# A change to a kernel

A Trainium2 kernel in raw Bass. Each change is traced through the code before it is run; then its result is given, and at the end why.

## The inputs

From the reference program:

~~~python
kernel_name = 'mk_decoder_postln_d1_seqx_r4_000eb5'
~~~

The reference program's inputs, by name, type and shape:

~~~text
x: float32 [1, 2048, 256]
ctx_1024: float32 [1, 1601, 256]
L0_attn_Wq: float32 [256, 512]
L0_attn_Wk: float32 [256, 512]
L0_attn_Wv: float32 [256, 512]
L0_attn_Wo: float32 [512, 256]
L0_attn_bo: float32 [256]
L0_xattn_Wq: float32 [256, 256]
L0_xattn_bq: float32 [256]
L0_xattn_Wk: float32 [256, 256]
L0_xattn_bk: float32 [256]
L0_xattn_Wv: float32 [256, 256]
L0_xattn_bv: float32 [256]
L0_xattn_Wo: float32 [256, 256]
L0_xattn_bo: float32 [256]
L0_ffn_gate_w: float32 [16, 256]
L0_ffn_w1: float32 [16, 128, 256]
L0_ffn_w3: float32 [16, 128, 256]
L0_ffn_w2: float32 [16, 256, 128]
L0_ffn_sw1: float32 [128, 256]
L0_ffn_sw3: float32 [128, 256]
L0_ffn_sw2: float32 [256, 128]
~~~

## The kernel

This version passes the check below. Parts that the changes do not touch are left out, as marked.

~~~python
from contextlib import ExitStack
import concourse.bass as bass
from concourse import mybir
F32 = mybir.dt.float32
BF16 = mybir.dt.bfloat16
F32R = mybir.dt.float32r
I32 = mybir.dt.int32
U32 = mybir.dt.uint32
ALU = mybir.AluOpType
ACT = mybir.ActivationFunctionType
X = mybir.AxisListType.X
XY = mybir.AxisListType.XY
P = 128
SEQ, DIM = 2048, 256
KEYS = 1601
TILES = SEQ // P
CHUNK = 512
CHUNKS = SEQ // CHUNK
TPC = CHUNK // P
DK = DIM // P
S_HEADS, S_DH = 8, 64
S_HID = S_HEADS * S_DH
SF = S_HID // P
S_SCALE = S_DH ** -0.5
C_HEADS, C_DH = 16, 16
C_SCALE = C_DH ** -0.5
GROUP = 4
GROUPS = C_HEADS // GROUP
KT = -(-KEYS // P)
LASTK = KEYS - (KT - 1) * P
VW = P // GROUP
SPLIT = 3
LEVELS = 2
SROWS = SPLIT * C_DH
# ... lines 35 to 37 left out
SIDES = 2
HALF = P // SIDES
PAIRS = GROUP // SIDES
MAIN = KEYS // CHUNK
REST = -(-(KEYS - MAIN * CHUNK) // 2) * 2
PIECES = MAIN + 1
# ... lines 44 to 51 stand in the diff
MOVE_DEN_AT = 7
DEN = CHUNK * GROUP // P
EXPERTS, HID, TOPK = 16, 128, 4
FFN = EXPERTS + 1
W_PARTS = DK + 1
GATE_FIRST = (CHUNKS - 1) * TPC
EPS = 1e-5
BATCHES = 2
TOKEN_TILES = (GATE_FIRST, TILES - GATE_FIRST)
FIRST_TOKEN = (0, GATE_FIRST)
# ... lines 62 to 66 left out
STAGE_BATCH = (0, 0, 0, 1)
# ... lines 68 to 70 left out
STAGE_HALF = tuple(n // 2 for n in STAGE_TILES)
# ... lines 72 to 88 left out
def krows(kt):
    return P if kt < KT - 1 else LASTK
# ... lines 91 to 95 left out
def decoder_layer(nc, a, out):
    with ExitStack() as ctx:
        def sb(name, shape, dt=F32):
            return ctx.enter_context(nc.sbuf_tensor(name, shape, dt))
        def sem(name):
            return ctx.enter_context(nc.semaphore(name))
# ... lines 102 to 111 left out
        def bank(n, w=1):
            return psum[:, n * CHUNK:(n + w) * CHUNK]
        NUM_BANK = 3
        x_rows = sb("x_rows", [P, TILES, ROW])
        x_sb = x_rows[:, :, 0:DIM]
# ... lines 117 to 119 left out
        ident = sb("ident", [P, P])
        half_neg = sb("half_neg", [P, TPC])
        stats = sb("stats", [P, TPC, 6])
        meanvar = sb("meanvar", [P, TPC, 2])
        var_eps = sb("var_eps", [P, TPC])
        rstd = sb("rstd", [P, TPC])
        bq_c = sb("bq_c", [P, DK])
# ... lines 127 to 133 left out
        bo_row, bv_row, boc_row = rows[:, 0, :], rows[:, 1, :], rows[:, 2, :]
# ... lines 135 to 145 left out
        before = sb("before", [P, P], F32R)
# ... lines 147 to 152 left out
        KW, VALS = C_HEADS // SIDES * KEYS, KT * C_HEADS * VW
        region1 = as_written.enter_context(nc.sbuf_tensor("region1", [P, KW + VALS], F32))
        ekT = region1[:, 0:SF * SEQ].rearrange("p (f n) -> p f n", f=SF)
        xk = region1[:, SF * SEQ:SF * SEQ + DK * S_HID].rearrange("p (k n) -> p k n", k=DK)
        vals = region1[:, KW:KW + VALS].rearrange("p (g t h w) -> p g t h w", g=GROUPS, t=KT, h=GROUP)
        region2 = as_written.enter_context(nc.sbuf_tensor("region2", [P, (3 * GROUP + 4 * PAIRS) * CHUNK], F32))
        def r2(at, n):
            return region2[:, at:at + n]
        ek = r2(0, TILES * CHUNK).rearrange("p (t n) -> p t n", t=TILES)
# ... lines 162 to 171 stand in the diff
        as_written.close()
        for_experts = ExitStack()
        w_all = for_experts.enter_context(
            nc.sbuf_tensor("w_all", [P, (EXPERTS + W_GAP) * W_PARTS, DIM], F32))
        sums = for_experts.enter_context(nc.sbuf_tensor("sums", [P, TILES, DIM], F32))
        given = for_experts.enter_context(nc.sbuf_tensor("given", [P, G_SLOTS, TOPK, DIM], F32))
        for_experts.close()
        kstack = sb("kstack", [P, C_HEADS // SIDES, KEYS], F32R)
        sb("place_of_vals_and_prob", [P, VALS + 3 * GROUP * CHUNK])
        qstack = sb("qstack", [P, 4, PAIRS, CHUNK], F32R)
        in_attention = ExitStack()
        xT = in_attention.enter_context(nc.sbuf_tensor("xT", [P, DK, SEQ], F32))
        region3 = in_attention.enter_context(nc.sbuf_tensor("region3", [P, R3], F32))
        def r3(at, n):
            return region3[:, at:at + n]
        wq_s, wk_s, wv_s = (r3(1024 * n, 1024).rearrange("p (k n) -> p k n", k=DK) for n in range(3))
        wo_s = r3(3072, 1024).rearrange("p (f n) -> p f n", f=SF)
        fold = r3(4096, 1024).rearrange("p (f n) -> p f n", f=SF)
# ... lines 190 to 195 stand in the diff
        den_c = sb("den_c", [P, DK, CHUNK])
        x2T = sb("x2T", [P, DK, CHUNK])
        w_shared = sb("w_shared", [P, W_PARTS, DIM])
        x_in = sb("x_in", [P, X_SLOTS, ROW])
        xT_in = sb("xT_in", [P, 3, DIM])
# ... lines 201 to 204 left out
        y_out = sb("y_out", [P, Y_SLOTS, DIM])
# ... lines 206 to 220 left out
        kc_ready, kc_copied, k_split, k_written, k_stacked, vc_ready, vc_copied, vals_ready, ones_written = sems(
            "kc_ready", "kc_copied", "k_split", "k_written", "k_stacked", "vc_ready", "vc_copied", "vals_ready",
            "ones_written")
        zeros_written, k_cleared, q_cleared = sems("zeros_written", "k_cleared", "q_cleared")
        (q_ready, q_centred, q_exp, qn_ready, qT_ready, qT_copied, y_ready, y_read, b_var, b_rstd,
         x1_ready, x1T_ready, x1T_copied, qp_ready, qf_copied, q_split, q_written) = sems(
# ... lines 227 to 229 left out
        q_stacked = sems(*(f"q_stacked{g}" for g in range(GROUPS)))
# ... lines 231 to 238 left out
        cleared_rows, sorted_cleared, x1_biased = sems("cleared_rows", "sorted_cleared", "x1_biased")
# ... lines 240 to 258 left out
        CHUNK_STEPS = GROUPS * KT
# ... lines 260 to 263 left out
        for c in range(CHUNKS - 1):
            first = CHUNK_STEPS * (c + 1)
# ... lines 266 to 277 left out
        for step in range(STEPS):
            STEP_SLOT.append(STEP_SLOT[-1] + GROUP + (step in EXTRA))
        def slot(s, j):
            return STEP_SLOT[s] + j
        LAST_GROUP = KT * (CHUNKS * GROUPS - 1)
        WIDE_FROM = STEP_SLOT[LAST_GROUP]
        WIDE_RING = tuple((WIDE_FROM + k) % 3 for k in range(3)) + (4, 5, 6, 7)
        assert units_until(LAST_GROUP - 3) == CHUNKS * GROUPS * UNITS
# ... lines 286 to 288 left out
            return bank(WIDE_RING[(n - WIDE_FROM) % len(WIDE_RING)])
        def emptied(s, j):
            return slot(s, j) + 1
        def extra_slot(what, arg):
# ... lines 293 to 299 stand in the diff
        for i in range(-AHEAD, len(WORK) + BEHIND):
            if i in LAST:
                IN_TURN.append(LAST[i])
            if i + AHEAD < len(WORK):
# ... lines 304 to 311 left out
        SCATTER_AT = {37 + 2 * k: divmod(k, TPC) for k in range(TOPK * TPC)}
        SORT_AT = {}
        for stage, first, pace in ((0, 114, 2), (1, 166, 1.5), (2, 196, 0.75)):
# ... lines 315 to 334 left out
        def _(sp):
            for n in range(CHUNKS):
                sp.dma_start(xT[:, :, n * CHUNK:(n + 1) * CHUNK],
                             a["xT"][:, n * CHUNK:(n + 1) * CHUNK].rearrange("(k p) n -> p k n", p=P)).then_inc(ld_xT[n], 16)
            sp.dma_start(ctxT, a["ctxT"].rearrange("(k p) n -> p k n", p=P)).then_inc(ld_ctx, 16)
            sp.dma_start(wk_c, a["L0_xattn_Wk"].rearrange("(k p) n -> p k n", p=P)).then_inc(ld_ctx, 16)
            sp.dma_start(x_sb[:, :, :], a["x"].rearrange("(t p) n -> p t n", p=P)).then_inc(ld_x, 16)
# ... lines 342 to 345 left out
            for row, name in ((bo_row, "L0_attn_bo"), (bv_row, "L0_xattn_bv"), (boc_row, "L0_xattn_bo")):
                sp.dma_start(row[:, :], a[name].rearrange("(a n) -> a n", a=1).broadcast_to([P, DIM])).then_inc(ld_bias, 16)
            sp.dma_start(bq_c[:, :], a["bq2"]).then_inc(ld_bias, 16)
# ... lines 349 to 357 left out
            for side in range(SIDES):
                sp.dma_start(kstack[HALF * side + SROWS:HALF * side + MROW, :, :].bitcast(F32).rearrange("r h n -> r (h n)"),
                             zeros_d.rearrange("(o a) b -> o (a b)", o=1)[:, 0:KW].broadcast_to([MROW - SROWS, KW])
                             ).then_inc(k_cleared, 16)
                row = HALF * side + MROW
                sp.dma_start(kstack[row:row + 1, :, :].bitcast(F32).rearrange("o h n -> o (h n)"),
                             ones_d.rearrange("(o a) b -> o (a b)", o=1)[:, 0:KW]).then_inc(k_stacked, 16)
            for f in range(DK):
                sp.wait_ge(k_split, f + 1)
                for k in range(LEVELS):
                    sp.dma_start(kparts_d[k, f * P:(f + 1) * P, :], kpart[:, k, f].bitcast(F32)).then_inc(k_written, 16)
# ... lines 369 to 398 left out
            def stack_max(G):
                sp.wait_ge(neg_ready, G + 1)
                if G >= 2:
                    sp.wait_ge(max_stacked, 16 * SIDES * (G - 1))
                sp.dma_start(max_d[G % 2].rearrange("w (a q) -> a w q", q=VW), negT[:, G % 2, :]).then_inc(max_written, 16)
                sp.wait_ge(max_written, 16 * (G + 1))
                for side in range(SIDES):
                    row = HALF * side + MROW
                    sp.dma_start(
                        qstack[row:row + 1, buffer(G), :, :].bitcast(F32).rearrange("o p n -> o (p n)"),
                        max_d[G % 2].rearrange("(o s w) n -> o s (w n)", o=2, s=SIDES)[0:1, side]).then_inc(max_stacked, 16)
            def move_num(G):
                c, g = divmod(G, GROUPS)
                k, first = divmod(g * GROUP * C_DH, P)
# ... lines 413 to 419 left out
                for h in range(GROUP):
                    sp.dma_start(num_c[first + C_DH * h:first + C_DH * (h + 1), k, :],
                                 numT[VW * h:VW * h + C_DH, :]).then_inc(num_moved, 16)
            def move_den(G):
                k, first = divmod(G % GROUPS * GROUP * C_DH, P)
# ... lines 425 to 433 left out
            for c in range(CHUNKS):
                sp.wait_ge(q_split, c + 1)
                sp.dma_start(qparts_d[:, :, c * CHUNK:(c + 1) * CHUNK].rearrange("k (f p) n -> p (k f) n", p=P),
                             qpart.bitcast(F32).rearrange("p k (f n) -> p (k f) n", f=DK)).then_inc(q_written, 16)
                if c == 0:
                    sp.wait_ge(q_written, 16)
# ... lines 440 to 456 left out
            def load_tile(i):
                kind, v = WORK[i]
                if kind == "expert":
                    b = int(v >= FIRST_SLOT[1])
                    if v in FIRST_SLOT:
                        for stage in range(STAGES):
                            if STAGE_BATCH[stage] == b:
                                for half in range(2):
                                    sp.wait_ge(scattered[stage][half], 16 * TOPK * STAGE_HALF[stage])
# ... lines 466 to 477 left out
                at = (t - FIRST_TOKEN[b]) * P * TOPK
                sp.dma_start(given[:, t % G_SLOTS, :, :],
                             given_d[b][at:at + P * TOPK, :].rearrange("(p j) n -> p j n", j=TOPK)
                             ).then_inc(ld_given[t % G_SLOTS], 16)
# ... lines 482 to 489 stand in the diff
                    stack_queries(G + 3)
                if kt == MOVE_NUM_AT and G >= 1:
                    move_num(G - 1)
                if kt == MOVE_DEN_AT and G >= 1:
                    move_den(G - 1)
                if kt == STACK_MAX_AT and G + 1 < CHUNKS * GROUPS:
                    stack_max(G + 1)
# ... lines 497 to 500 left out
                if s == KT + 6:
# ... lines 502 to 505 left out
                if s in LOADS_AT:
                    e = LOADS_AT[s]
                    if e < BELOW:
                        sp.wait_ge(ring_full, emptied(KT * G - 1, GROUP - 1))
                    else:
                        sp.wait_ge(pv_done, KT * (CHUNKS * GROUPS - 2))
# ... lines 512 to 530 left out
        def _(pool):
            k = [0]
            def link(ins):
                k[0] += 1
                ins.then_inc(pool_step, 1)
                pool.wait_ge(pool_step, k[0])
            pool.memset(context, 0.0).then_inc(zeros_ready, 1)
# ... lines 538 to 561 left out
            pool.memset(region1[:, KW:KW + VALS].rearrange("p (n w) -> p n w", w=VW)[:, :, C_DH:VW], 1.0).then_inc(zeros_ready, 1)
            for t in range(TILES):
                pool.tensor_tensor(x_sb[:, t, :], x_sb[:, t, :], bo_row[:, :], ALU.add).then_inc(x_biased, 1)
            def inverse_deviation(var, done, t, w):
                pool.wait_ge(var, t + 1)
                at = t % TPC if w == 1 else 0
                pool.tensor_tensor(rstd[:, at:at + w], var_eps[:, at:at + w], half_neg[:, 0:w],
                                   ALU.pow).then_inc(done, 1)
            def mark(stage, half, j):
                n = STAGE_HALF[stage]
                at = STAGE_FIRST[stage] + half * n
                first = at - FIRST_TOKEN[STAGE_BATCH[stage]]
                if j >= 1:
                    pool.wait_ge(scattered[stage][half], 16 * j * n)
# ... lines 576 to 578 left out
            def scatter(stage, half, t, j):
                pool.indirect_dma_start(out=sorted_d[STAGE_BATCH[stage]][:, :],
                                        out_offset=bass.IndirectOffsetOnAxis(ap=slots[:, t, j:j + 1], axis=0),
                                        in_=x_rows[:, t, :], in_offset=None).then_inc(scattered[stage][half], 16)
            def sort_row(stage, j, t):
                half, first = divmod(t, STAGE_HALF[stage])
# ... lines 585 to 587 left out
                if first == 0:
                    mark(stage, half, j)
                scatter(stage, half, STAGE_FIRST[stage] + t, j)
            def give(i):
                kind, v = WORK[i]
                if kind == "expert":
                    pool.wait_ge(y_copied, v + 1)
                    pool.indirect_dma_start(
                        out=given_d[int(v >= FIRST_SLOT[1])][:, :],
                        out_offset=bass.IndirectOffsetOnAxis(
                            ap=x_in[:, v % X_SLOTS, DIM:DIM + 1].bitcast(I32), axis=0),
                        in_=y_out[:, v % Y_SLOTS, :], in_offset=None).then_inc(y_stored[v % Y_SLOTS], 16)
            def inverse_variance(t):
# ... lines 601 to 619 stand in the diff
                      base=TOKEN_TILES[0] * P * TOPK, channel_multiplier=1).then_inc(cleared_rows, 2)
            def divide(c, k):
                pool.wait_ge(den_moved, 16 * (GROUPS * c + GROUPS // DK * (k + 1)))
                pool.wait_ge(num_moved, 16 * GROUP * (GROUPS * c + GROUPS // DK * (k + 1)))
                if c >= 1 and k == 0:
                    pool.wait_ge(ring_full, extra_slot("proj", (c - 1, TPC - 1)) + 1)
                pool.tensor_tensor(attnT[:, k, :], num_c[:, k, :], den_c[:, k, :], ALU.mult).then_inc(attn_ready, 1)
            def add_attention(c, t):
                at = TPC * c + t
                pool.wait_ge(ring_read, extra_slot("proj", (c, t)) + 1)
                pool.tensor_tensor(x_sb[:, at, :], proj[:, t, :], x_sb[:, at, :], ALU.add).then_inc(co_read, 1)
            def normalise(c):
                pool.wait_ge(c_rstd, c + 1)
                for t in range(TPC):
                    at = TPC * c + t
                    pool.tensor_scalar(x_sb[:, at, :], x_sb[:, at, :], meanvar[:, t, 0:1], rstd[:, t:t + 1],
                                       ALU.subtract, ALU.mult).then_inc(x2_ready, 1)
# ... lines 637 to 667 left out
            t, half = TILES - 1, TOPK // 2
# ... lines 669 to 674 left out
            pool.tensor_tensor(sums[:, t, :], mine[:, 0, :], sums[:, t, :], ALU.add).then_inc(last_combined, 1)
# ... lines 676 to 678 left out
        def _(act):
            act.dma_start(wk_s, a["L0_attn_Wk"].rearrange("(k p) n -> p k n", p=P)).then_inc(ld_wk, 16)
            for f in range(SF):
                act.wait_ge(kmax_ready, f + 1)
                act.activation(ekT[:, f, :], bank(4 * (f % 2), 4), ACT.Exp, bias=nkmax[:, f:f + 1],
                               accum_out=ksum[:, f:f + 1]).then_inc(k_exp, 1)
            for t in range(TILES):
                act.wait_ge(ekT_ready, t + 1)
                act.activation(ek[:, t, :], bank(4 + t % 2), ACT.Copy).then_inc(ek_copied, 1)
            act.wait_ge(xk_ready, 1)
# ... lines 689 to 729 stand in the diff
                    act.wait_ge(den_in, 16 * G)
                    act.wait_ge(num_moved, 16 * GROUP * G)
                act.activation(numT[:, :], bank(NUM_BANK), ACT.Copy).then_inc(num_copied, 1)
            def copy_proj(c, t, n):
# ... lines 734 to 736 left out
                act.activation(proj[:, t, :], ring(n)[:, 0:DIM], ACT.Copy).then_inc(ring_read, 1)
            def copy_x2T(c, k, n):
# ... lines 739 to 741 left out
                act.activation(x2T[:, k, :], ring(n), ACT.Copy).then_inc(ring_read, 1)
            def copy_logits(c, half, n):
                act.wait_ge(ring_full, n + 1)
                at = TPC * c + 2 * half
                act.activation(logits[:, at:at + 2, :].rearrange("p t e -> p (t e)"),
                               ring(n)[:, 0:2 * EXPERTS], ACT.Copy).then_inc(ring_read, 1)
            def copy_rank(stage, n):
# ... lines 749 to 752 left out
                act.activation(rank[:, 0:w, :].rearrange("p t e -> p (t e)"),
                               ring(n)[:, 0:w * EXPERTS], ACT.Copy).then_inc(ring_read, 1)
# ... lines 755 to 758 left out
            def last_x2T(k):
                act.wait_ge(x2T_ready, k + 1)
                act.activation(x2T[:, k, :], turn_bank("x2T", k), ACT.Copy).then_inc(x2T_copied, 1)
            def last_logits():
                act.wait_ge(logits_ready, 1)
                act.activation(logits[:, GATE_FIRST:TILES, :].rearrange("p t e -> p (t e)"),
                               turn_bank("logits", 0)[:, 0:TPC * EXPERTS], ACT.Copy).then_inc(logits_copied, 1)
            def last_rank():
                act.wait_ge(rank_ready, 1)
                act.wait_ge(slots_ready, STAGES - 1)
                act.activation(rank[:, 0:TPC + 1, :].rearrange("p t e -> p (t e)"),
                               turn_bank("rank", 0)[:, 0:(TPC + 1) * EXPERTS], ACT.Copy).then_inc(rank_copied, 1)
            def copy_rows(i):
# ... lines 772 to 774 left out
                act.activation(xT_in[:, i % 3, :], turn_bank("tile", i)[:, 0:DIM], ACT.Copy).then_inc(xT_copied, 1)
# ... lines 776 to 780 left out
            def copy_act(i):
# ... lines 782 to 784 left out
                act.activation(actT[:, i % 2, :], bank(i % 2)[:, 0:P], ACT.Copy).then_inc(actT_copied, 1)
            def take_out(i):
                kind, v = WORK[i]
                if kind == "expert":
                    act.wait_ge(y_done, i + 1)
                    if v >= Y_SLOTS:
# ... lines 791 to 801 stand in the diff
                    if j == (2 if s >= LAST_GROUP else 1):
                        if kt == 1 and G >= 1:
                            copy_num(G - 1)
# ... lines 805 to 808 left out
                n = slot(s, GROUP)
                if what == "proj":
                    copy_proj(*arg, n)
                elif what == "x2T":
                    copy_x2T(*arg, n)
                elif what == "logits":
# ... lines 815 to 839 left out
        def _(pe):
# ... lines 841 to 885 left out
            for f in range(SF):
# ... lines 887 to 891 left out
            cross_keys(1, 3)
            pe.wait_ge(ctx_copied, 2)
            for j in range(SF):
# ... lines 895 to 900 stand in the diff
            def max_unit(u):
                G, p, qt, n = unit(u)
                g = G % GROUPS
# ... lines 904 to 911 stand in the diff
                for at, t in enumerate(tiles):
                    for side in range(SIDES):
                        rows_of = slice(HALF * side, HALF * side + MROW)
                        mm = pe.matmul(bank(unit_bank(u) + side)[:, at * w:(at + 1) * w],
# ... lines 916 to 988 stand in the diff
                    pe.wait_ge(ring_read, n - len(WIDE_RING) + 1)
                elif k >= 3:
                    pe.wait_ge(max_read, CHUNKS * GROUPS * UNITS)
                elif n >= 3:
                    pe.wait_ge(ring_read, n - 2)
            def scores(s, j):
                G, kt = divmod(s, KT)
                g, r = G % GROUPS, krows(kt)
                n = slot(s, j)
                if kt == 0 and j == 0:
                    pe.wait_ge(max_stacked, 16 * SIDES * (G + 1))
                ring_free(n)
                p, side = divmod(j, SIDES)
# ... lines 1002 to 1004 left out
            def weigh(s, half):
# ... lines 1006 to 1008 left out
                if half == 0:
                    pe.wait_ge(ring_read, emptied(s, GROUP - 1))
# ... lines 1011 to 1017 left out
            def weigh_whole(s):
                G, kt = divmod(s, KT)
                g, r = G % GROUPS, krows(kt)
                pe.wait_ge(ring_read, emptied(s, GROUP - 1))
# ... lines 1022 to 1143 left out
            def turn_act(i):
# ... lines 1145 to 1147 left out
                pe.transpose(bank(i % 2)[:, 0:P], act_h[:, i % 2, :], ident[:, :]).then_inc(actT_ready, 1)
            def outer(i):
# ... lines 1150 to 1156 left out
                pe.matmul(bank(2 + i % 2)[:, 0:DIM], actT[:, i % 2, :], part_of(kind, v, DK),
                          start=True, stop=True).then_inc(y_done, 1)
            def behind_scores(s):
                what, arg = EXTRA.get(s, (None, None))
                n = slot(s, GROUP)
                if what == "proj":
                    out_proj(*arg, n)
                elif what == "x2T":
                    turn_x2(*arg, n)
                elif what == "logits":
                    gate_logits(*arg, n)
                elif what == "rank":
                    ring_free(n)
# ... lines 1170 to 1177 stand in the diff
                    weigh(s - 2, 0)
                for u in units[0:1]:
                    max_unit(u)
                scores(s, 0)
# ... lines 1182 to 1184 left out
                for u in units[1:]:
                    max_unit(u)
# ... lines 1187 to 1199 left out
            pe.wait_ge(max_read, CHUNKS * GROUPS * UNITS)
            for i in range(-AHEAD, len(WORK) + BEHIND):
# ... lines 1202 to 1220 left out
                if i == 2:
                    pe.wait_ge(num_copied, CHUNKS * GROUPS)
# ... lines 1223 to 1225 left out
        def _(dve):
            n = [0]
            def link(ins):
                n[0] += 1
                ins.then_inc(vec_step, 1)
                dve.wait_ge(vec_step, n[0])
            dve.memset(attnT[:, 0, :], 0.0).then_inc(idle_ready, 1)
            for f in range(SF):
                dve.wait_ge(kT_ready, f + 1)
                dve.tensor_reduce(nkmax[:, f:f + 1], bank(4 * (f % 2), 4), X, ALU.max, negate=True).then_inc(kmax_ready, 1)
            dve.wait_ge(k_exp, SF)
            link(dve.reciprocal(krec[:, :], ksum[:, :]))
            dve.wait_ge(ctx_ready, 1)
            dve.wait_ge(zeros_ready, 1)
            for half in (0, S_DH):
                dve.tensor_copy(context[half:half + S_DH, :, half:half + S_DH],
                                bank(4)[half:half + S_DH, :].rearrange("p (f n) -> p f n", f=SF)
                                [:, :, half:half + S_DH]).then_inc(ctx_copied, 1)
            dve.wait_ge(fold_ready, 1)
            for j in range(SF):
# ... lines 1246 to 1257 stand in the diff
            qmax = [small[:, 32 * b:32 * b + S_HEADS] for b in range(2)]
            qsum = [small[:, 32 * b + 8:32 * b + 8 + S_HEADS] for b in range(2)]
            qrec = [small[:, 32 * b + 16:32 * b + 16 + S_HEADS] for b in range(2)]
            def heads(ap):
                return ap.rearrange("p (h d) -> p h d", h=S_HEADS)
            def spread(ap):
                return ap.rearrange("p (h o) -> p h o", o=1).broadcast_to([P, S_HEADS, S_DH])
            def read_max(u):
                G, p, qt, n = unit(u)
                dve.wait_ge(max_scores, u + 1)
                both = bank(unit_bank(u), SIDES).rearrange("p (b n) -> p b n", b=SIDES)
                if qt is None:
                    dve.tensor_reduce(mpart[:, G % 2, :, :, p, n].rearrange("p t b -> p b t"),
                                      both[:, :, 0:TPC * REST].rearrange("p b (t n) -> p b t n", t=TPC),
# ... lines 1272 to 1296 stand in the diff
                        dve.wait_ge(q_centred, i - 1)
                        dve.wait_ge(qn_ready, i - 1)
# ... lines 1299 to 1323 stand in the diff
                                       mpart[:, G % 2].rearrange("p t s h n -> p t (s h) n"), X, ALU.max, negate=True))
                if G >= 2:
                    dve.wait_ge(max_written, 16 * (G - 1))
                dve.transpose(negT[:, G % 2, :], negmax[:, G % 2, :]).then_inc(neg_ready, 1)
            def invert(G):
                dve.wait_ge(den_in, 16 * (G + 1))
                dve.reciprocal(den[:, G % 2, :], den[:, G % 2, :]).then_inc(den_ready, 1)
            def divide_last():
                k = DK - 1
                dve.wait_ge(den_moved, 16 * CHUNKS * GROUPS)
                dve.wait_ge(num_moved, 16 * GROUP * CHUNKS * GROUPS)
                dve.tensor_tensor(attnT[:, k, :], num_c[:, k, :], den_c[:, k, :], ALU.mult).then_inc(last_attn_ready, 1)
            def add_attention(c, t):
# ... lines 1337 to 1343 left out
                dve.tensor_tensor(x_sb[:, at, :], change, x_sb[:, at, :], ALU.add).then_inc(co_read, 1)
# ... lines 1345 to 1348 left out
            def normalise(c, rsig, done):
                dve.wait_ge(rsig, c + 1)
                for t in range(TPC):
                    dve.tensor_scalar(x_sb[:, TPC * c + t, :], x_sb[:, TPC * c + t, :], meanvar[:, t, 0:1],
                                      rstd[:, t:t + 1], ALU.subtract, ALU.mult).then_inc(done, 1)
            def add_eps(sig):
                dve.tensor_scalar(var_eps[:, :], meanvar[:, :, 1], EPS, None, ALU.add).then_inc(sig, 1)
            def wide(ap, n):
                return ap.rearrange("p (t o) -> p t o", o=1).broadcast_to([P, n, EXPERTS])
            def gate_centre(c):
# ... lines 1359 to 1366 left out
                dve.tensor_tensor(work, logits[:, lo:hi, :], wide(one, n), ALU.subtract).then_inc(gate_centred, 1)
# ... lines 1368 to 1375 left out
            def gate_top(c):
                for t in range(TPC * c, TPC * (c + 1)):
                    ins = dve.max(top8[:, t, :], probs[:, t, :])
                link(ins)
            def gate_which(c):
                for t in range(TPC * c, TPC * (c + 1)):
                    ins = dve.max_index(which8[:, t, :], top8[:, t, :], probs[:, t, :])
# ... lines 1383 to 1474 left out
            def tile_owners(b):
                n = SLOT_TILES[b]
                first, other = who[:, 0, 0:n], who[:, 1, 0:n]
# ... lines 1478 to 1505 left out
            def combine(t):
                n = t % G_SLOTS
                half = TOPK // 2
# ... lines 1509 to 1675 left out
~~~

## The check

Each version is built for the chip and then run in the instruction-level simulator with its race detector on. The run must end, and the outputs must be finite and agree with the reference within bounds. A version can fail by a data race, a semaphore race, a deadlock, NaN or inf, wrong values, a read of memory that it has not written, or a refusal by the build. The simulator fills memory that was never written with NaN and refuses most reads of bytes that still belong to an earlier tile.

## Change 1, to the kernel above

~~~diff
--- before.py
+++ after.py
@@ -44,8 +44,12 @@
 UNITS = TPC * PAIRS * MAIN + PAIRS
 PER_STEP = UNITS // KT
 LEAD = KT + 2
-FIRST_UNIT_AT = TILES + 7
-UNITS_IN_LOOP = TILES + 13 - FIRST_UNIT_AT
+FRONT = TILES + 8
+TURN_Q, ATTEND, TURN_X = 1, 3, 5
+QUERIES_AT = 9
+FIRST_UNIT_AT = 14
+UNITS_IN_LOOP = 2 * (FRONT - FIRST_UNIT_AT)
+ONE_PAIR = 6
 STACK_MAX_AT = 11
 MOVE_NUM_AT = 3
 INVERT_AT = 6
@@ -162,10 +166,6 @@
         context = r2(TILES * CHUNK, SF * P).rearrange("p (f n) -> p f n", f=SF)
         kf = r2(0, DK * KEYS).rearrange("p (f n) -> p f n", f=DK)
         kpart = r2(DK * KEYS, LEVELS * DK * KEYS).bitcast(F32R).rearrange("p (k f n) -> p k f n", k=LEVELS, f=DK)
-        qexp = r2(0, 2 * S_HID).rearrange("p (b n) -> p b n", b=2)
-        qnorm = r2(1024, 2 * S_HID).rearrange("p (b n) -> p b n", b=2)
-        qsT = r2(2048, 2 * S_HID).rearrange("p (b n) -> p b n", b=2)
-        resid = r2(3072, 2 * DIM).rearrange("p (b n) -> p b n", b=2)
         qf = r2(3584, DK * CHUNK)
         qpart = r2(4608, LEVELS * DK * CHUNK).bitcast(F32R).rearrange("p (k n) -> p k n", k=LEVELS)
         prob = r2(0, 3 * GROUP * CHUNK).rearrange("p (b h n) -> p b h n", b=3, h=GROUP)
@@ -190,6 +190,8 @@
         ctxT = r3(5120, DK * KEYS).rearrange("p (k n) -> p k n", k=DK)
         wq_c, wk_c, wv_c = (r3(5120 + DK * KEYS + 512 * n, 512).rearrange("p (k n) -> p k n", k=DK)
                             for n in range(3))
+        qexp, qnorm, qsT = (r3(1024 * n, 2 * S_HID).rearrange("p (b n) -> p b n", b=2) for n in range(1, 4))
+        resid = r3(5120 + DK * KEYS + 512, 2 * DIM).rearrange("p (b n) -> p b n", b=2)
         in_attention.close()
         proj = sb("proj", [P, TPC, DIM])
         num_c = sb("num_c", [P, DK, CHUNK])
@@ -293,7 +295,18 @@
             step = next(k for k, v in EXTRA.items() if v == (what, arg))
             return slot(step, GROUP)
         def unit_bank(u):
-            return (4, 6)[u % 2]
+            if u < ONE_PAIR:
+                return 6
+            return (0 if u < UNITS else 4, 6)[u % 2]
+        def vals_bank(t):
+            return (2 if t < 5 else 6) + t % 2
+        def vals_at(i):
+            return [t for t in (2 * i + 1, 2 * i + 2) if t < KT]
+        def queries_at(i):
+            c, f = divmod(i - QUERIES_AT, TPC)
+            return [(c, f)] if 0 <= c < CHUNKS and f < DK else []
+        def units_at(i):
+            return [2 * (i - FIRST_UNIT_AT) + n for n in range(2)] if i >= FIRST_UNIT_AT else [None, None]
         LAST = {6: ("proj", 0), 8: ("proj", 1), 10: ("proj", 2), 12: ("proj", 3), 16: ("x2T", 0), 17: ("x2T", 1),
                 20: ("logits", 0), 29: ("rank", 0)}
         IN_TURN = []
@@ -482,8 +495,8 @@
             def store_row(t):
                 sp.wait_ge(out_ready, t + 1)
                 sp.dma_start(out[t * P:(t + 1) * P, :], sums[:, t, :]).then_inc(out_written, 16)
+            stack_max(0)
             stack_queries(GROUPS - 1)
-            stack_max(0)
             for s in range(STEPS):
                 G, kt = divmod(s, KT)
                 if kt == 0 and 1 <= G and G + 3 < CHUNKS * GROUPS:
@@ -601,19 +614,35 @@
                 k = t % TPC
                 pool.wait_ge(d_var, t + 1)
                 pool.tensor_tensor(rstd[:, k:k + 1], var_eps[:, k:k + 1], half_neg[:, 0:1], ALU.pow).then_inc(d_rstd, 1)
-            for t in range(TILES):
-                inverse_deviation(b_var, b_rstd, t, 1)
-            for t in range(TILES):
-                pool.wait_ge(x1T_ready, t + 1)
-                pool.tensor_tensor(x_sb[:, t, :], x_sb[:, t, :], boc_row[:, :], ALU.add).then_inc(x1_biased, 1)
-            pool.wait_ge(zeros_ready, 2)
-            for t in range(KT):
+            def add_value_bias(t):
                 r = krows(t)
                 pool.wait_ge(vc_copied, t + 1)
                 pool.tensor_tensor(vals[0:r, :, t, :, 0:C_DH], vals[0:r, :, t, :, 0:C_DH],
                                    bv_row[0:r, :].rearrange("p (g h d) -> p g h d", g=GROUPS, h=GROUP),
                                    ALU.add).then_inc(vals_ready, 1)
-            pool.wait_ge(qf_copied, DK * CHUNKS)
+            pool.wait_ge(zeros_ready, 2)
+            for i in range(FRONT):
+                t = i - 4
+                if 0 <= t < TILES:
+                    pool.wait_ge(b_rstd, t + 1)
+                    pool.tensor_scalar(x_sb[:, t, :], resid[:, t % 2, :], meanvar[:, t % TPC, 0:1],
+                                       rstd[:, t % TPC:t % TPC + 1], ALU.subtract, ALU.mult).then_inc(x1_ready, 1)
+                for c, f in queries_at(i - 2):
+                    if f == DK - 1:
+                        pool.wait_ge(qf_copied, 2 * DK * (c + 1))
+                        if c >= 1:
+                            pool.wait_ge(q_written, 16 * c)
+                        pool.tensor_tensor(qpart[:, 1, :], qf, qpart[:, 0, :].bitcast(F32), ALU.subtract).then_inc(q_split, 1)
+                t = i - TURN_X - 1
+                if 0 <= t < TILES:
+                    pool.wait_ge(x1T_ready, t + 1)
+                    pool.tensor_tensor(x_sb[:, t, :], x_sb[:, t, :], boc_row[:, :], ALU.add).then_inc(x1_biased, 1)
+                if 0 <= i - 3 < TILES:
+                    inverse_deviation(b_var, b_rstd, i - 3, 1)
+                for t in (2 * i, 2 * i + 1):
+                    if t < KT:
+                        add_value_bias(t)
+            pool.wait_ge(qf_copied, 2 * DK * CHUNKS)
             pool.wait_ge(vc_copied, KT)
             link(pool.memset(x_in[:, :, :], 0.0))
             pool.iota(x_in[:, :, DIM:DIM + 1].bitcast(I32).rearrange("p t o -> p (t o)"), pattern=[[P, X_SLOTS]],
@@ -689,41 +718,49 @@
             for k in range(DK):
                 act.activation(xk[:, k, :], bank(6 + k), ACT.Copy).then_inc(xk_copied, 1)
             act.wait_ge(ld_bias, 16 * 7)
-            for f in range(DK):
+            def copy_keys(f):
                 act.wait_ge(kc_ready, f + 1)
                 act.activation(kf[:, f, :], psum[:, 4 * f * CHUNK:4 * f * CHUNK + KEYS], ACT.Identity,
                                bias=bk_c[:, f:f + 1]).then_inc(kc_copied, 1)
-            for i in range(TILES + 13):
+            def copy_values(t):
+                r = krows(t)
+                act.wait_ge(vc_ready, t + 1)
+                act.activation(vals[0:r, :, t, :, 0:C_DH],
+                               bank(vals_bank(t))[0:r, 0:DIM].rearrange("p (g h d) -> p g h d", g=GROUPS, h=GROUP),
+                               ACT.Copy).then_inc(vc_copied, 1)
+            copy_keys(0)
+            for i in range(FRONT):
+                for c, f in queries_at(i - 1):
+                    act.wait_ge(qp_ready, DK * c + f + 1)
+                    if c == 0:
+                        act.wait_ge(k_written, 16 * LEVELS * DK)
+                    elif f == 0:
+                        act.wait_ge(q_split, c)
+                        act.wait_ge(q_written, 16 * c)
+                    half = slice(f * CHUNK, (f + 1) * CHUNK)
+                    act.activation(qpart[:, 0, half], bank(5), ACT.Identity, bias=bq_c[:, f:f + 1]).then_inc(qf_copied, 1)
+                    act.activation(qf[:, half], bank(5), ACT.Identity, bias=bq_c[:, f:f + 1]).then_inc(qf_copied, 1)
+                if i == 0:
+                    copy_values(0)
+                for t in vals_at(i):
+                    copy_values(t)
                 if i < TILES:
                     act.wait_ge(q_centred, i + 1)
                     act.activation(qexp[:, i % 2, :], qexp[:, i % 2, :], ACT.Exp).then_inc(q_exp, 1)
-                t = i - 2
+                if i == 0:
+                    copy_keys(1)
+                t = i - TURN_X
+                if 0 <= t < TILES:
+                    act.wait_ge(x1T_ready, t + 1)
+                    act.activation(xT[:, :, t * P:(t + 1) * P],
+                                   bank(4)[:, 0:DK * P].rearrange("p (k n) -> p k n", k=DK),
+                                   ACT.Copy).then_inc(x1T_copied, 1)
+                t = i - TURN_Q
                 if 0 <= t < TILES:
                     act.wait_ge(qT_ready, t + 1)
                     if t >= 2:
                         act.wait_ge(y_ready, t - 1)
-                    act.activation(qsT[:, t % 2, :], bank(2 + t % 2), ACT.Copy).then_inc(qT_copied, 1)
-                t = i - 6
-                if 0 <= t < TILES:
-                    act.wait_ge(x1T_ready, t + 1)
-                    act.activation(xT[:, :, t * P:(t + 1) * P],
-                                   bank(5)[:, 0:DK * P].rearrange("p (k n) -> p k n", k=DK),
-                                   ACT.Copy).then_inc(x1T_copied, 1)
-                t = i - TILES
-                if 0 <= t < KT:
-                    r = krows(t)
-                    act.wait_ge(vc_ready, t + 1)
-                    act.activation(vals[0:r, :, t, :, 0:C_DH],
-                                   bank(t % 2)[0:r, 0:DIM].rearrange("p (g h d) -> p g h d", g=GROUPS, h=GROUP),
-                                   ACT.Copy).then_inc(vc_copied, 1)
-                if (i - 11) % TPC == 0 and 0 <= (i - 11) // TPC < CHUNKS:
-                    c = (i - 11) // TPC
-                    act.wait_ge(qp_ready, c + 1)
-                    if c >= 1:
-                        act.wait_ge(q_split, c)
-                    for f in range(DK):
-                        act.activation(qf[:, f * CHUNK:(f + 1) * CHUNK], bank(6 + f), ACT.Identity,
-                                       bias=bq_c[:, f:f + 1]).then_inc(qf_copied, 1)
+                    act.activation(qsT[:, t % 2, :], bank(2), ACT.Copy).then_inc(qT_copied, 1)
             def copy_num(G):
                 act.wait_ge(pv_done, KT * (G + 1))
                 if G >= 1:
@@ -791,11 +828,14 @@
                         act.wait_ge(y_stored[v % Y_SLOTS], 16 * (v // Y_SLOTS))
                     act.activation(y_out[:, v % Y_SLOTS, :], bank(2 + i % 2)[:, 0:DIM], ACT.Copy,
                                    scale=x_in[:, v % X_SLOTS, DIM + 1:DIM + 2]).then_inc(y_copied, 1)
-            act.wait_ge(q_written, 16 * CHUNKS)
             for s in range(STEPS):
                 G, kt = divmod(s, KT)
                 c, at = divmod(s, CHUNK_STEPS)
                 rows_of = krows(kt)
+                if s == 1:
+                    act.wait_ge(q_split, CHUNKS)
+                if s == 2:
+                    act.wait_ge(q_written, 16 * CHUNKS)
                 if s >= 3:
                     act.wait_ge(pv_done, s - 2)
                 for j in range(GROUP):
@@ -895,6 +935,26 @@
                 mm = pe.matmul(bank(4 + j // 2)[:, (j % 2) * DIM:(j % 2 + 1) * DIM], context[:, j, :],
                                wo_s[:, j, :], start=True, stop=True)
             mm.then_inc(fold_ready, 1)
+            def query(i):
+                if i >= 2:
+                    pe.wait_ge(q_centred, i - 1)
+                for k in range(DK):
+                    mm = pe.matmul(bank(i % 2), xT[:, k, i * P:(i + 1) * P], wq_s[:, k, :],
+                                   start=(k == 0), stop=(k == DK - 1))
+                mm.then_inc(q_ready, 1)
+            def value(t):
+                if t >= 2:
+                    pe.wait_ge(vc_copied, t - 1)
+                if t == 5:
+                    pe.wait_ge(kc_copied, 2)
+                r = krows(t)
+                for k in range(DK):
+                    mm = pe.matmul(bank(vals_bank(t))[0:r, 0:DIM], ctxT[:, k, t * P:t * P + r], wv_c[:, k, :],
+                                   start=(k == 0), stop=(k == DK - 1))
+                mm.then_inc(vc_ready, 1)
+            pe.wait_ge(kc_copied, 1)
+            value(0)
+            query(0)
             pe.wait_ge(fold_copied, 1)
             cross_keys(1, 0)
             cross_keys(1, 1).then_inc(kc_ready, 1)
@@ -904,8 +964,19 @@
                 if u % UNITS == 0:
                     pe.wait_ge(q_stacked[g], 16 * SPLIT * SIDES * (G // GROUPS + 1))
                     pe.wait_ge(q_cleared, 16 * SIDES * (1 if G < GROUPS - 1 else 2))
-                if u >= 2:
+                if u == 0:
+                    pe.wait_ge(vc_copied, KT)
+                    pe.wait_ge(k_stacked, 16 * (SPLIT + 1) * SIDES)
+                    pe.wait_ge(k_cleared, 16 * SIDES)
+                elif u < ONE_PAIR:
+                    pe.wait_ge(max_read, u)
+                else:
                     pe.wait_ge(max_read, u - 1)
+                if u == ONE_PAIR:
+                    pe.wait_ge(q_centred, TILES)
+                if u == UNITS:
+                    pe.wait_ge(x1T_copied, TILES)
+                    pe.wait_ge(qf_copied, 2 * DK * CHUNKS)
                 tiles = range(TPC) if qt is None else (qt,)
                 w = REST if qt is None else CHUNK
                 keys = slice(KEYS - REST, KEYS) if qt is None else slice(n * CHUNK, (n + 1) * CHUNK)
@@ -916,73 +987,56 @@
                                        qstack[rows_of, buffer(G), p, t * P:(t + 1) * P],
                                        kstack[rows_of, g * PAIRS + p, keys], start=True, stop=True)
                 mm.then_inc(max_scores, 1)
-            pe.wait_ge(kc_copied, 1)
-            for i in range(TILES + 13):
-                if i < TILES:
-                    if i >= 2:
-                        pe.wait_ge(q_centred, i - 1)
-                    for k in range(DK):
-                        mm = pe.matmul(bank(i % 2), xT[:, k, i * P:(i + 1) * P], wq_s[:, k, :],
-                                       start=(k == 0), stop=(k == DK - 1))
-                    mm.then_inc(q_ready, 1)
-                t = i - 2
-                if 0 <= t < TILES:
-                    pe.wait_ge(qn_ready, t + 1)
-                    if t >= 2:
-                        pe.wait_ge(qT_copied, t - 1)
-                    for f in range(SF):
-                        mm = pe.transpose(bank(2 + t % 2)[:, f * P:(f + 1) * P],
-                                          qnorm[:, t % 2, f * P:(f + 1) * P], ident[:, :])
-                    mm.then_inc(qT_ready, 1)
-                t = i - 3
+            for i in range(FRONT):
+                first, second = units_at(i)
+                if first is not None:
+                    max_unit(first)
+                if 0 < i < TILES:
+                    query(i)
+                t = i - ATTEND
                 if 0 <= t < TILES:
                     pe.wait_ge(qT_copied, t + 1)
                     if t == 0:
-                        pe.wait_ge(kc_copied, 2)
-                    if t >= 1:
+                        pe.wait_ge(vc_copied, 4)
+                    else:
                         pe.wait_ge(y_read, t)
                     for f in range(SF):
-                        mm = pe.matmul(bank(4)[:, 0:DIM], qsT[:, t % 2, f * P:(f + 1) * P], fold[:, f, :],
+                        mm = pe.matmul(bank(3)[:, 0:DIM], qsT[:, t % 2, f * P:(f + 1) * P], fold[:, f, :],
                                        start=(f == 0), stop=(f == SF - 1))
                     mm.then_inc(y_ready, 1)
-                t = i - 6
+                t = i - TURN_X
                 if 0 <= t < TILES:
                     pe.wait_ge(x1_ready, t + 1)
-                    if t >= 1:
+                    if t == 0:
+                        pe.wait_ge(kc_copied, 2)
+                    else:
                         pe.wait_ge(x1T_copied, t)
                     for k in range(DK):
-                        mm = pe.transpose(bank(5)[:, k * P:(k + 1) * P], x_sb[:, t, k * P:(k + 1) * P], ident[:, :])
+                        mm = pe.transpose(bank(4)[:, k * P:(k + 1) * P], x_sb[:, t, k * P:(k + 1) * P], ident[:, :])
                     mm.then_inc(x1T_ready, 1)
-                if (i - 10) % TPC == 0 and 0 <= (i - 10) // TPC < CHUNKS:
-                    c = (i - 10) // TPC
+                for t in vals_at(i):
+                    value(t)
+                t = i - TURN_Q
+                if 0 <= t < TILES:
+                    pe.wait_ge(qn_ready, t + 1)
+                    if t == 0:
+                        pe.wait_ge(vc_copied, 5)
+                    else:
+                        pe.wait_ge(qT_copied, t)
+                    for f in range(SF):
+                        mm = pe.transpose(bank(2)[:, f * P:(f + 1) * P],
+                                          qnorm[:, t % 2, f * P:(f + 1) * P], ident[:, :])
+                    mm.then_inc(qT_ready, 1)
+                if second is not None:
+                    max_unit(second)
+                for c, f in queries_at(i):
                     pe.wait_ge(x1T_copied, TPC * (c + 1))
-                    if c >= 1:
-                        pe.wait_ge(qf_copied, DK * c)
-                    for f in range(DK):
-                        for k in range(DK):
-                            mm = pe.matmul(bank(6 + f), wq_c[:, k, f * P:(f + 1) * P],
-                                           xT[:, k, c * CHUNK:(c + 1) * CHUNK], start=(k == 0), stop=(k == DK - 1))
+                    if c + f >= 1:
+                        pe.wait_ge(qf_copied, 2 * (DK * c + f))
+                    for k in range(DK):
+                        mm = pe.matmul(bank(5), wq_c[:, k, f * P:(f + 1) * P],
+                                       xT[:, k, c * CHUNK:(c + 1) * CHUNK], start=(k == 0), stop=(k == DK - 1))
                     mm.then_inc(qp_ready, 1)
-                t = i - TILES
-                if 0 <= t < KT:
-                    if t == 0:
-                        pe.wait_ge(q_centred, TILES)
-                    if t >= 2:
-                        pe.wait_ge(vc_copied, t - 1)
-                    r = krows(t)
-                    for k in range(DK):
-                        mm = pe.matmul(bank(t % 2)[0:r, 0:DIM], ctxT[:, k, t * P:t * P + r], wv_c[:, k, :],
-                                       start=(k == 0), stop=(k == DK - 1))
-                    mm.then_inc(vc_ready, 1)
-                if i >= FIRST_UNIT_AT:
-                    u = i - FIRST_UNIT_AT
-                    if u == 0:
-                        pe.wait_ge(k_stacked, 16 * (SPLIT + 1) * SIDES)
-                        pe.wait_ge(k_cleared, 16 * SIDES)
-                        pe.wait_ge(y_read, TILES)
-                    if u == 1:
-                        pe.wait_ge(qf_copied, DK * CHUNKS)
-                    max_unit(u)
             def ring_free(n):
                 k = n - WIDE_FROM
                 if k >= len(WIDE_RING):
@@ -1170,8 +1224,9 @@
                     ranks(arg[1], ring(n)).then_inc(ring_full, 1)
             for u in range(UNITS_IN_LOOP, units_until(-1)):
                 max_unit(u)
-            pe.wait_ge(vc_copied, KT)
             pe.wait_ge(vals_ready, KT)
+            pe.wait_ge(y_read, TILES)
+            pe.wait_ge(max_read, UNITS)
             for s in range(LAST_GROUP):
                 units = list(range(units_until(s - 1), units_until(s)))
                 if s >= 2:
@@ -1246,12 +1301,13 @@
                 ins = dve.tensor_scalar(fold[:, j, :], bank(4 + j // 2)[:, (j % 2) * DIM:(j % 2 + 1) * DIM],
                                         krec[:, j:j + 1], S_SCALE, ALU.mult, ALU.mult)
             ins.then_inc(fold_copied, 1)
-            for f in range(DK):
+            def split_keys(f):
                 dve.wait_ge(kc_copied, f + 1)
                 link(dve.tensor_scalar(kpart[:, 0, f, :], kf[:, f, :], C_SCALE, None, ALU.mult))
-                ins = dve.scalar_tensor_tensor(out=kpart[:, 1, f, :], in0=kf[:, f, :], scalar=C_SCALE,
-                                               in1=kpart[:, 0, f, :].bitcast(F32), op0=ALU.mult, op1=ALU.subtract)
-                ins.then_inc(k_split, 1)
+                dve.scalar_tensor_tensor(out=kpart[:, 1, f, :], in0=kf[:, f, :], scalar=C_SCALE,
+                                         in1=kpart[:, 0, f, :].bitcast(F32), op0=ALU.mult,
+                                         op1=ALU.subtract).then_inc(k_split, 1)
+            split_keys(0)
             def norm_stats(r, at, last, signal):
                 link(dve.bn_stats(stats[:, at, :], r))
                 link(dve.bn_aggr(meanvar[:, at, :], stats[:, at, :]))
@@ -1272,25 +1328,10 @@
                                       X, ALU.max).then_inc(max_read, 1)
                 else:
                     dve.tensor_reduce(mpart[:, G % 2, qt, :, p, n], both, X, ALU.max).then_inc(max_read, 1)
-            for i in range(TILES + 13):
-                t = i - 4
-                if 0 <= t < TILES:
-                    dve.wait_ge(y_ready, t + 1)
-                    dve.wait_ge(x_biased, t + 1)
-                    if t == 0:
-                        dve.wait_ge(k_written, 16 * LEVELS * DK)
-                    if t >= 2:
-                        dve.wait_ge(x1_ready, t - 1)
-                    dve.tensor_tensor(resid[:, t % 2, :], bank(4)[:, 0:DIM], x_sb[:, t, :], ALU.add).then_inc(y_read, 1)
-                    dve.wait_ge(y_read, t + 1)
-                    norm_stats(resid[:, t % 2, :], t % TPC, None, None)
-                    dve.tensor_scalar(var_eps[:, t % TPC:t % TPC + 1], meanvar[:, t % TPC, 1:2], EPS, None,
-                                      ALU.add).then_inc(b_var, 1)
-                t = i - 5
-                if 0 <= t < TILES:
-                    dve.wait_ge(b_rstd, t + 1)
-                    dve.tensor_scalar(x_sb[:, t, :], resid[:, t % 2, :], meanvar[:, t % TPC, 0:1],
-                                      rstd[:, t % TPC:t % TPC + 1], ALU.subtract, ALU.mult).then_inc(x1_ready, 1)
+            for i in range(FRONT):
+                first, second = units_at(i)
+                if first is not None:
+                    read_max(first)
                 if i < TILES:
                     dve.wait_ge(q_ready, i + 1)
                     if i >= 2:
@@ -1299,25 +1340,29 @@
                     link(dve.tensor_reduce(qmax[i % 2], heads(bank(i % 2)), X, ALU.max))
                     dve.tensor_tensor(heads(qexp[:, i % 2, :]), heads(bank(i % 2)), spread(qmax[i % 2]),
                                       ALU.subtract).then_inc(q_centred, 1)
-                t = i - 1
+                t = i - 3
                 if 0 <= t < TILES:
-                    dve.wait_ge(q_exp, t + 1)
-                    link(dve.tensor_reduce(qsum[t % 2], heads(qexp[:, t % 2, :]), X, ALU.add))
-                    link(dve.reciprocal(qrec[t % 2], qsum[t % 2]))
+                    dve.wait_ge(y_ready, t + 1)
+                    dve.wait_ge(x_biased, t + 1)
                     if t >= 2:
-                        dve.wait_ge(qT_ready, t - 1)
-                    dve.tensor_tensor(heads(qnorm[:, t % 2, :]), heads(qexp[:, t % 2, :]), spread(qrec[t % 2]),
+                        dve.wait_ge(x1_ready, t - 1)
+                    dve.tensor_tensor(resid[:, t % 2, :], bank(3)[:, 0:DIM], x_sb[:, t, :], ALU.add).then_inc(y_read, 1)
+                    dve.wait_ge(y_read, t + 1)
+                    norm_stats(resid[:, t % 2, :], t % TPC, None, None)
+                    dve.tensor_scalar(var_eps[:, t % TPC:t % TPC + 1], meanvar[:, t % TPC, 1:2], EPS, None,
+                                      ALU.add).then_inc(b_var, 1)
+                if second is not None:
+                    read_max(second)
+                if i == 3:
+                    split_keys(1)
+                if i < TILES:
+                    dve.wait_ge(q_exp, i + 1)
+                    link(dve.tensor_reduce(qsum[i % 2], heads(qexp[:, i % 2, :]), X, ALU.add))
+                    link(dve.reciprocal(qrec[i % 2], qsum[i % 2]))
+                    if i >= 2:
+                        dve.wait_ge(qT_ready, i - 1)
+                    dve.tensor_tensor(heads(qnorm[:, i % 2, :]), heads(qexp[:, i % 2, :]), spread(qrec[i % 2]),
                                       ALU.mult).then_inc(qn_ready, 1)
-                if (i - 12) % TPC == 0 and 0 <= (i - 12) // TPC < CHUNKS:
-                    c = (i - 12) // TPC
-                    if c == CHUNKS - 1:
-                        for u in range(UNITS_IN_LOOP):
-                            read_max(u)
-                    dve.wait_ge(qf_copied, DK * (c + 1))
-                    if c >= 1:
-                        dve.wait_ge(q_written, 16 * c)
-                    link(dve.tensor_copy(qpart[:, 0, :], qf))
-                    dve.tensor_tensor(qpart[:, 1, :], qf, qpart[:, 0, :].bitcast(F32), ALU.subtract).then_inc(q_split, 1)
             def finish_max(G):
                 dve.wait_ge(max_read, UNITS * (G + 1))
                 link(dve.tensor_reduce(negmax[:, G % 2, 0:TPC * GROUP].rearrange("p (h t) -> p t h", t=TPC),
~~~

### Trace

1. The diff, hunk by hunk.
 - Constants: `FRONT = TILES + 8`, `QUERIES_AT = 9`, `FIRST_UNIT_AT = 14`, `UNITS_IN_LOOP`, `ONE_PAIR = 6`.
 - qexp, qnorm, qsT and resid leave region2 for region3.
 - Schedule helpers: `unit_bank` changed; new `vals_bank`, `vals_at`, `queries_at`, `units_at`.
 - SP: `stack_max(0)` goes before `stack_queries(GROUPS - 1)`.
 - Pool: one loop over FRONT with x1, the q split, the two bias adds and the deviation. Its final wait becomes `2 * DK * CHUNKS`.
 - ACT: `copy_keys`, `copy_values`, query copies into qpart and qf from bank 5, x1T from bank 4, qsT from bank 2. The `q_written` wait before the steps moves to s == 2, and a `q_split` wait is added at s == 1.
 - PE: `query`, `value`, new waits in `max_unit`, a reordered loop, and waits before the scores.
 - DVE: `split_keys`, a reordered loop; x1 and the q split are removed.

2. Constants. TILES = 16, CHUNKS = 4, TPC = 4, DK = 2, KT = 13, REST = 66, UNITS = 26. FRONT = 24, so every `range(FRONT)` loop runs i = 0..23. UNITS_IN_LOOP = 2 * 10 = 20, which matches `units_at` giving units 0,1 at i = 14 and 18,19 at i = 23.

3. Region3 reuse. qexp is 1024..2048 (wk_s), qnorm 2048..3072 (wv_s), qsT 3072..4096 (wo_s), and resid starts at 8834, the place of wk_c. Could resid overwrite wk_c while keys are projected? DVE first writes it after `dve.wait_ge(y_ready, t + 1)`. That increment comes from a PE matmul issued after cross_keys(1, ..), and the Trainium skill's page "TensorE: Matmul & The Clock Gate" says MATMULs complete in program order. wo_s is last read for `fold_ready`, and qsT is written only after `qT_ready`, a later PE instruction. Both overlaps are ordered. No extra bytes are allocated.

4. Early PSUM banks. Keys f = 0 fill banks 0..3, and PE waits `kc_copied, 1` before value(0) in bank 2 and query(0) in bank 0. Values t < 5 use banks 2 and 3. Value 5 goes to bank 7 after `if t == 5: pe.wait_ge(kc_copied, 2)`. Attend uses bank 3 after `vc_copied, 4` (t = 3 was its last value). Turning q uses bank 2 after `vc_copied, 5` (t = 4 was the last there). x1T uses bank 4 after `kc_copied, 2`. Each handover has its wait.

5. Could the pipeline cycle in a middle trip, i = 10? PE attends t = 7, needing qT_copied 8, which ACT gives at its i = 8. PE turns x t = 5, needing x1_ready 6 from Pool at i = 9. That needs b_rstd 6 from Pool at i = 8, and b_var 6 from DVE at i = 8. DVE's y_ready 8 at i = 10 is the attend just named. Each wait points at an earlier trip, or at an earlier place within the trip, so there is no cycle here.

6. Units. At i = 14 unit 0 uses banks 6,7 after `vc_copied, KT`, since value 12 went out at i = 5. Unit 6 at i = 17 takes banks 0,1 after `q_centred, TILES`; query 15 was at i = 15. Unit 26 takes banks 4,5 after `x1T_copied, TILES` and `qf_copied, 16`. Scores later take banks 0..2 after `max_read, UNITS`, and `weigh` takes bank 3 (`NUM_BANK`) after `y_read, TILES`. These are closed.

7. Now the queries, trip by trip on each engine. `queries_at(i)` does divmod(i - 9, 4) and accepts f < 2.
 - PE uses `queries_at(i)`: chunk 0 at 9, 10; chunk 1 at 13, 14; chunk 2 at 17, 18; chunk 3 at 21, 22. All lie inside 0..23.
 - ACT uses `queries_at(i - 1)`: chunk 0 at 10, 11, and chunk 3 at 22, 23. The last is the final trip, still inside. qf_copied gets two increments for each of 8 halves, 16 in all.
 - Pool uses `queries_at(i - 2)` and acts only for `f == DK - 1`: chunk 0 at i = 12, chunk 1 at 16, chunk 2 at 20, chunk 3 at i = 24.
 `for i in range(FRONT)` stops at 23, where `queries_at(21)` is [(3, 0)] with f = 0. The split of chunk 3 is therefore never emitted.

8. Is the fourth split emitted anywhere else? Straight after the Pool loop come `pool.wait_ge(qf_copied, 2 * DK * CHUNKS)`, the vc_copied wait and the x_in memset. The DVE block that incremented q_split for c up to 3 is removed. In the old loop chunk 3 sat at i = 24 of `range(TILES + 13)` = 0..28, inside the range. Some unchanged Pool and DVE lines are left out, but the old code counted exactly four splits from the removed block. q_split thus ends at 3.

9. Who waits for the fourth? SP runs `for c in range(CHUNKS): sp.wait_ge(q_split, c + 1)`. At c = 3 it wants 4 and stops for ever. `stack_max(0)` stands behind it on SP, so max_stacked never rises. PE gets through units 20..25, whose q_stacked[0] was served with chunk 0, and then scores(0, 0) waits `max_stacked, 16 * SIDES * 1` = 32, which never comes. ACT waits at s = 0 for ring_full from those scores; its own `act.wait_ge(q_split, CHUNKS)` at s = 1 would also be unmet. Swapping the two SP calls changes nothing, because both stand after the blocked loop.

10. Could a race show earlier? On ACT, qpart and qf for chunk c >= 1 are rewritten only after `q_split, c` and `q_written, 16 * c`. For c = 0, `k_written, 64` guards kpart, and Pool inherits that through qf_copied. Pool's qpart[:, 1] write also waits `q_written, 16 * c`. Pool's x1 reads resid[t % 2] after `b_rstd`, and DVE rewrites that slot after `x1_ready, t - 1`. meanvar and rstd turn over every four tiles behind the same signal. prob buffer 1 (2048..4096) overlaps qf behind q_split, and buffer 2 overlaps qpart behind q_written. No race appears before the hang.

11. Operand legality. Pool's new tensor_scalar and tensor_tensor operands (x_sb, resid, meanvar, rstd, qf, qpart) are all in SBUF, so the ban on GpSimd touching PSUM is kept. ACT writes qpart as F32R from bank 5, an ordinary output. Nothing points to a refusal.

12. Weighing. The one fault found is certain on every schedule: Pool's lag of two puts chunk 3's split on trip 24 of a loop that ends at 23. SP then waits for q_split 4 against a final value of 3, and PE, ACT and DVE stall behind it. The forecast is a deadlock, before any output is written.

Verdict before the run: it deadlocks (chance of passing: 3 in 100).

### Result

The version deadlocked.

~~~text
DeadlockException: Deadlock detected!
simulate(): machine quiescent with 56 timeline(s) still parked — deadlock:
  core 0 I-1037: parked on SemWait { wait: SyncWait { sync_type: semaphore, id: 170, ant_name: Some("den_moved"), wait_mode: sem_ge_imm, wait_value: Some(32), wait_reg: None }, receive_overhead_ns: 8 }
  core 0 I-123: parked on SemWait { wait: SyncWait { sync_type: semaphore, id: 151, ant_name: Some("q_split"), wait_mode: sem_ge_imm, wait_value: Some(4), wait_reg: None }, receive_overhead_ns: 0 }
  core 0 I-15502: parked on SemWait { wait: SyncWait { sync_type: semaphore, id: 157, ant_name: Some("max_scores"), wait_mode: sem_ge_imm, wait_value: Some(32), wait_reg: None }, receive_overhead_ns: 7 }
[cut]
~~~

## Trying a fix

Steps 7 to 9 found this: I-123 is SP's wait for `q_split` at 4. I-1037 matches Pool's `divide(0, 0)`, `den_moved` 32, and I-15502 DVE's `read_max(31)`, `max_scores` 32. The list is cut. Pool needs trip 24; the other engines' loops fit.

~~~diff
--- before.py
+++ after.py
@@ -622,5 +622,5 @@
                                    ALU.add).then_inc(vals_ready, 1)
             pool.wait_ge(zeros_ready, 2)
-            for i in range(FRONT):
+            for i in range(FRONT + 1):
                 t = i - 4
                 if 0 <= t < TILES:
~~~

At i = 24 `queries_at(22)` gives (3, 1), so Pool emits the fourth split after `qf_copied` 16 and `q_written` 48. The tile, deviation and value-bias branches are all out of range there, so no other count moves. SP then passes its last wait and reaches `stack_max(0)`. The remaining risk is a fault that the hang hid, in the early scores or the reused memory; the handovers traced look ordered. Chance of passing: 85 in 100.

The patched version passed the check.

The pass confirms that the extra Pool trip, i = 24, cures the fault: the fourth split is emitted and the hang is gone (the patched version was not run on a chip). It adds no wait beyond the two that stand in front of that split, on `qf_copied` and `q_written`, and gives up no part of the change. The forecast's "SP then passes its last wait" is too wide: that is the last wait on `q_split`, and `stack_max(0)` still waits for `neg_ready`. Moving the split to an earlier trip would be another place to mend.

## Why change 1 failed

The deciding rule comes from the code: a wait for at least 4 on a semaphore raised by 1 each time, as `q_split` is, needs four increments, so every lagged item has to fall inside the loop's range or be emitted after the loop. Before the change, chunk 3's split stood at i = 24 of `range(TILES + 13)`, which runs to 28. A chip would hang too (not run); the Trainium skill's "Debugging Trainium Hangs" lists unsatisfiable semaphore waits as a cause.

The trace in hindsight. The forecast was right. Step 7 decided it, by placing Pool's last split on trip 24; steps 8 and 9 followed it to SP's wait for 4.

Step 9 has one false count: "PE gets through units 20..25". DVE is parked in `read_max(31)`, so units 0 to 30 had most likely been scored: PE passed unit 25 and issued unit 30 before stopping. The bound `units_until(-1)` and DVE's later calls of `read_max` stand in left-out lines, and so does the claim that `q_stacked[0]` was served with chunk 0. ACT's `ring_full` wait at s = 0 also rests on left-out lines.

The patched version's pass bears out, for this check, the findings of steps 3 to 6, 10 and 11 that no other fault lay behind the hang.

To carry over. When work moves into a software-pipelined loop with a new trip count and its own lag, compute the trip of its last item on each engine and compare the increments emitted with the largest value waited for.
